# A change to a kernel

A Trainium2 kernel in raw Bass. Each change is traced through the code before it is run; then its result is given, and at the end why.

## The inputs

From the reference program:

~~~python
kernel_name = 'mk_xattn_seq_d1_seqx_r8_1af5b7'
_drawn_inputs = setup_inputs
def setup_inputs(seed: int=0):
    np.random.seed(seed)
    _w = jnp.asarray
    def _rec_inputs():
        import jax
        import jax.numpy as jnp
        _rk = jax.random.key(seed)
        x = -0.0002928 + 1 * jax.random.normal(jax.random.fold_in(_rk, 1), (16, 100, 128), jnp.float32)
        _lenS = 100 - jax.random.randint(jax.random.fold_in(_rk, 7), (16,), 0, max(1, 100 // 4) + 1, jnp.int32)
        _lenS2 = 1444 - jax.random.randint(jax.random.fold_in(_rk, 8), (16,), 0, max(1, 1444 // 4) + 1, jnp.int32)
        _ctx_1024P = jax.random.normal(jax.random.fold_in(_rk, 11), (16, 16, 128), jnp.float32)
        _ctx_1024c = jax.random.dirichlet(jax.random.fold_in(_rk, 511), 0.3 * jnp.ones((16,), jnp.float32), (16, 1444))
        _ctx_1024t = jnp.einsum('bsk,bkd->bsd', _ctx_1024c, _ctx_1024P)
        _ctx_1024t = _ctx_1024t * jax.lax.rsqrt(jnp.mean(jnp.square(_ctx_1024t)) + 1e-12) * 0.953939
        ctx_1024 = -1.39393e-06 + 0.999914 * (_ctx_1024t + 0.3 * jax.random.normal(jax.random.fold_in(_rk, 611), (16, 1444, 128), jnp.float32))
        return (x, ctx_1024)
    x, ctx_1024 = _rec_inputs()
    def _L0_xattn_setup():
        import jax, jax.numpy as jnp
        import numpy as np
        NUM_HEADS = 16
        NEG = jnp.float32(-2 ** 32 + 1)
        key = jax.random.key(seed)
        ks = jax.random.split(key, 6)
        B, S, D = (2, 256, 128)
        init = (2.0 / (D + D)) ** 0.5
        return {'queries': jax.random.normal(ks[0], (B, S, D), jnp.float32), 'keys': jax.random.normal(ks[1], (B, S, D), jnp.float32), 'values': jax.random.normal(ks[2], (B, S, D), jnp.float32), 'Wq': jax.random.normal(ks[3], (D, D), jnp.float32) * init, 'bq': jnp.zeros((D,), jnp.float32), 'Wk': jax.random.normal(ks[4], (D, D), jnp.float32) * init, 'bk': jnp.zeros((D,), jnp.float32), 'Wv': jax.random.normal(ks[5], (D, D), jnp.float32) * init, 'bv': jnp.zeros((D,), jnp.float32)}
    _L0_xattn_all = _L0_xattn_setup()
    _L0_xattn_in = {k: v for k, v in _L0_xattn_all.items() if k in ('Wq', 'bq', 'Wk', 'bk', 'Wv', 'bv')}
    del _L0_xattn_all
    return {'x': x, 'ctx_1024': ctx_1024, 'L0_xattn_Wq': _L0_xattn_in['Wq'], 'L0_xattn_bq': _L0_xattn_in['bq'], 'L0_xattn_Wk': _L0_xattn_in['Wk'], 'L0_xattn_bk': _L0_xattn_in['bk'], 'L0_xattn_Wv': _L0_xattn_in['Wv'], 'L0_xattn_bv': _L0_xattn_in['bv']}
def setup_inputs(seed=0):
    import zlib
    import numpy as np
    out = dict(_drawn_inputs(seed))
    spreads = {'L0_xattn_bq': (0.0, 0.8), 'L0_xattn_bk': (0.0, 2.0), 'L0_xattn_bv': (0.0, 0.1)}
    factors = {}
    for name, (base, spread) in spreads.items():
        noise = np.random.default_rng([zlib.crc32(name.encode()), seed]).standard_normal(out[name].shape)
        drawn = base * np.exp(spread * noise) if base else spread * noise
        out[name] = jnp.asarray(drawn.astype(out[name].dtype))
    for name, factor in factors.items():
        out[name] = (out[name] * factor).astype(out[name].dtype)
    return out
~~~

## The kernel

This version passes the check below. Parts that the changes do not touch are left out, as marked.

~~~python
from contextlib import ExitStack
import concourse.bass as bass
from concourse import mybir
F32 = mybir.dt.float32
F32R = mybir.dt.float32r
I32 = mybir.dt.int32
ALU = mybir.AluOpType
ACT = mybir.ActivationFunctionType
AX = mybir.AxisListType
P = 128
BANK = 512
SLOTS = 4
HEADS = 16
QUAD = 4
PAIR = 2
VCOLS = 32
TILE = 128
SCORE_SLOTS = 3
PROB_SLOTS = 8
LEAD = 2
BOUND_LIMIT = 60.0
DEN_FLOOR = 1e-30
WARM_UPS = 9
NEG = float(2 ** 32)
def attention(
    nc: bass.Bass,
# ... lines 27 to 36 left out
):
    B, SQ, D = x.shape
    SK = ctxT.shape[2]
    DH = D // HEADS
    SCALE = 1.0 / DH ** 0.5
    KT = -(-SK // P)
    SKP = KT * P
    QUADS = HEADS // QUAD
    PAIRS = HEADS // PAIR
    HALVES = 2
    HALF_PAIRS = PAIRS // HALVES
    HALF_QUADS = QUADS // HALVES
    UNITS = KT * HALVES
    TILES = P // TILE
    TILE_HEADS = QUAD // TILES
    TCOLS = TILE_HEADS * SQ
    QCOLS = QUAD * SQ
    PCOLS = PAIR * SQ
    VW = D + 1
    VGROUP = 3
    VGROUPS = KT // VGROUP
    KCHUNKS = SKP // BANK
    QB = 4
    QGROUPS = B // QB
    assert D == P and DH * QUAD == 32 and VGROUP * VW <= BANK and HALF_PAIRS * VCOLS == P
    assert UNITS % SCORE_SLOTS == 0 and UNITS % PROB_SLOTS == 0 and B % 2 == 0 and B % QB == 0
    assert LEAD * HALF_QUADS == VGROUPS
    assert QB * SQ <= BANK and 2 * QB * SQ <= SK and QGROUPS <= QUADS and QCOLS <= BANK and HALVES * PCOLS <= BANK
    KPIECES = 2
    Q_BANKS = (0, 5, 6, 7)
    K_BANKS = (1, 2, 3)
    V_BANKS = (0, 1, 2, 3)
    Q_SPREAD_BANK = 4
    K_SPREAD_BANKS = (4, 5, 6, 7)
    assert SLOTS * DH == 32 and TILES in (1, HALF_QUADS) and HALF_QUADS * QCOLS == HALF_PAIRS * PCOLS
    REPLICAS = SLOTS * QUADS
    Q_HIGH, Q_LOW, K_HIGH, K_LOW = range(4)
    ctx = ExitStack()
    with ctx:
        def sb(name, shape, dt=F32):
            return ctx.enter_context(nc.sbuf_tensor(name, shape, dt))
        def sem(name):
            return ctx.enter_context(nc.semaphore(name))
# ... lines 80 to 82 left out
        wk_mixed = sb("wk_mixed", [P, D])
# ... lines 84 to 91 left out
        keyT = sb("keyT", [P, 2, SKP])
        queryT = sb("queryT", [P, B * SQ])
        query_rep = sb("query_rep", [P, QUADS, B * SQ], F32R)
        query_bd = sb("query_bd", [P, 2, QUADS, TCOLS], F32R)
# ... lines 96 to 99 left out
        k_parts = sb("k_parts", [P, 2, QUADS, SKP], F32R)
# ... lines 101 to 105 left out
        probs = sb("probs", [P, PROB_SLOTS, HALF_QUADS, QCOLS])
# ... lines 107 to 131 left out
        psum = ctx.enter_context(nc.psum_tensor("psum", [P, SCORE_SLOTS * HALF_QUADS + 2, BANK], F32))
        scores_ps = psum[:, 0:SCORE_SLOTS * HALF_QUADS, :].rearrange("p (a b) c -> p a b c", b=HALF_QUADS)
        o_ps = psum[:, SCORE_SLOTS * HALF_QUADS, :]
        work_ps = psum[:, SCORE_SLOTS * HALF_QUADS + 1, :]
# ... lines 136 to 163 left out
        first_projected = sem("first_projected")
        first_evacuated = sem("first_evacuated")
        work_filled = sem("work_filled")
# ... lines 167 to 179 left out
        o_copied = sem("o_copied")
# ... lines 181 to 207 left out
        FIRST_WORKS = KCHUNKS + VGROUPS + KCHUNKS
        WORKS = VGROUPS + 1 + KCHUNKS
        def works_before(b):
            if isinstance(b, int) and b == 0:
                return 0
            skipped = KCHUNKS if isinstance(b, int) and b == B - 1 else 0
            return FIRST_WORKS + WORKS * (b - 1) - skipped
        def pairs_loop(eng, first, last, body):
            with nc.Fori(0, (last - first) // 2, engines=[eng.engine], hint_back_edge=True) as i:
                for k in range(2):
                    body(first + k + 2 * i, (first + k) % 2)
        def general_path(eng, body, after=lambda: None):
            eng.wait_ge(path_chosen, 1)
            passed = eng.value_load(bounded[0:1, 0:1], min_val=0, max_val=B)
            with eng.If(passed < B):
                with nc.Fori(0, B, engines=[eng.engine]) as b:
                    body(b)
                after()
        def row(ap, b):
            return ap[b] if isinstance(b, int) else ap[bass.ds(b, 1)].rearrange("a p n -> (a p) n")
        def x_rows(b):
            return x_sb[:, b, :] if isinstance(b, int) else x_sb[:, bass.ds(b, 1), :].rearrange("q a d -> q (a d)")
        block = ctx.enter_context(nc.Block())
        @block.sync
        def _(sp):
            def load_keys(b, parity):
                sp.dma_start(keyT[:, parity, 0:SK], row(ctxT, b)).then_inc(key_loaded[parity], 16)
            def replicate(parity, source, slots):
                for t in range(QUADS):
                    for s in slots:
                        sp.dma_start(k_parts[s:P:SLOTS, parity, t, 0:SK].bitcast(F32),
                                     source[t:P:QUADS, :].bitcast(F32)).then_inc(k_replicated, 16)
            def spread_keys(b, parity):
                sp.wait_ge(k_high_ready, b + 1)
                replicate(parity, k_high, (0, 2))
                sp.wait_ge(k_low_ready, b + 1)
                replicate(parity, k_low, (1, 3))
            def store(b):
                sp.wait_ge(out_ready, b + 1)
                sp.dma_start(row(out, b), x_rows(b)).then_inc(out_stored, 16)
            sp.dma_start(wk_sb[:], Wk).then_inc(wk_loaded, 16)
            for c in range(KCHUNKS):
                end = min((c + 1) * BANK, SK)
                sp.dma_start(keyT[:, 0, c * BANK:end], ctxT[0][:, c * BANK:end]
                             ).then_inc(first_keys_loaded[c], 16)
            sp.dma_start(wv_sb[:, 0:D], Wv).then_inc(wv_loaded, 16)
            sp.dma_start(bv_sb[:], bv.to_broadcast([P, D])).then_inc(wv_loaded, 16)
            load_keys(1, 1)
            sp.dma_start(x_sb[:], x.rearrange("b q d -> q b d")).then_inc(x_loaded, 16)
            for ready, count, source, slots in ((q_relued, 2 * QGROUPS, q_high, (0, 1)), (q_split, 3, q_low, (2, 3))):
                sp.wait_ge(ready, count)
                for t in range(QUADS):
                    for n in slots:
                        sp.dma_start(
                            query_rep[n:P:SLOTS, t, :].rearrange("p (g n) -> p g n", n=QB * SQ).bitcast(F32),
                            source[t:P:QUADS].bitcast(F32)).then_inc(q_replicated, 16)
            sp.wait_ge(first_evacuated, KCHUNKS + VGROUPS)
            load_keys(2, 0)
            sp.wait_ge(first_q_selected, 1)
            sp.wait_ge(q_replicated, 16 * REPLICAS)
            spread_keys(1, 1)
            sp.wait_ge(work_filled, KCHUNKS + VGROUPS)
            load_keys(3, 1)
            sp.wait_ge(scores_ready, UNITS)
            spread_keys(2, 0)
            def batch(b, parity, load=True, spread=True):
                if load:
                    sp.wait_ge(work_filled, works_before(b) + WORKS - 1)
                    load_keys(b + 3, 1 - parity)
                store(b - 1)
                if spread:
                    sp.wait_ge(scores_ready, UNITS * (b + 1))
                    spread_keys(b + 2, parity)
            pairs_loop(sp, 1, B - 3, batch)
            batch(B - 3, (B - 3) % 2, load=False)
            store(B - 3)
            store(B - 2)
            store(B - 1)
            sp.wait_ge(out_stored, 16 * B)
            def general(b):
                sp.dma_start(x_rows(b), row(x, b)).then_inc(g_loaded, 16)
                sp.dma_start(keyT[:, 0, 0:SK], row(ctxT, b)).then_inc(g_loaded, 16)
                sp.wait_ge(g_out_made, b + 1)
                sp.dma_start(row(out, b), g_out[:]).then_inc(g_stored, 16)
            general_path(sp, general, lambda: sp.wait_ge(g_stored, 16 * B))
        @block.gpsimd
        def _(pool):
# ... lines 295 to 310 left out
            pool.wait_ge(mask_step, 1 + QUAD)
            nc.gpsimd.memset(keyT[:, :, SK:SKP], 0.0).then_inc(pads_zeroed, 1)
            nc.gpsimd.memset(wv_sb[:, D:VW], 1.0).then_inc(pads_zeroed, 1)
            nc.gpsimd.memset(ident[:], 0.0).then_inc(ident_ready, 1)
# ... lines 315 to 318 left out
            nc.gpsimd.memset(values[:, 0, :, :, PAIR * DH + 1:], 0.0).then_inc(values_zeroed, 1)
            nc.gpsimd.memset(k_parts[:, :, :, SK:SKP].bitcast(F32), 0.0).then_inc(pads_zeroed, 1)
            pool.wait_ge(q_projected, QGROUPS)
            nc.gpsimd.memset(values[:, 1, :, :, PAIR * DH + 1:], 0.0).then_inc(values_zeroed, 1)
        @block.scalar
        def _(act):
# ... lines 325 to 333 left out
            def relu_queries(g):
                act.wait_ge(q_projected, g + 1)
                for target in (queryT[:, g * QB * SQ:(g + 1) * QB * SQ], q_high[:, g, :]):
                    nc.scalar.activation(target, psum[:, Q_BANKS[g], 0:QB * SQ], ACT.Relu, bias=bq_sb[:]
                                         ).then_inc(q_relued, 1)
# ... lines 339 to 356 left out
            def batch(b, parity):
                for u in range(UNITS):
                    act.wait_ge(scores_ready, UNITS * b + u + 1)
                    if not isinstance(b, int) or b > 0 or u >= PROB_SLOTS:
                        act.wait_ge(pv_done, UNITS * b + u + 1 - PROB_SLOTS)
                    nc.scalar.activation(probs[:, u % PROB_SLOTS], scores_ps[:, u % SCORE_SLOTS, :, 0:QCOLS],
                                         ACT.Exp, scale=SCALE).then_inc(probs_ready, 1)
# ... lines 364 to 366 left out
            def general(b):
                with nc.Fori(0, HEADS, engines=[act.engine]) as h:
                    n = b * HEADS + h
                    act.wait_ge(g_masked, 4 * n + 4)
                    nc.scalar.activation(g_scores[:, 0:SK], g_scores[:, 0:SK], ACT.Exp, bias=g_stat[:, 1:2],
                                         accum_out=g_stat[:, 2:3]).then_inc(g_exped, 1)
            general_path(act, general)
        @block.tensor
        def _(pe):
            def work(index):
                if not isinstance(index, int) or index > 0:
                    pe.wait_ge(work_free, index)
            def project_keys(bank, parity, c, part, parts):
                end = min((c + 1) * BANK, SK)
                step = BANK // parts
                at, to = c * BANK + part * step, min(c * BANK + (part + 1) * step, end)
                return nc.tensor.matmul(bank[:, at - c * BANK:to - c * BANK], wk_mixed[:], keyT[:, parity, at:to],
                                        start=True, stop=True)
            def project_values(bank, parity, g, n):
                kt = g * VGROUP + n
                return nc.tensor.matmul(bank[:, n * VW:(n + 1) * VW], keyT[:, parity, kt * P:(kt + 1) * P],
                                        wv_sb[:], start=True, stop=True)
            def transpose_outputs():
                for n in range(HALVES * PAIR):
                    mm = nc.tensor.transpose(work_ps[0:SQ, n * P:(n + 1) * P], o_sb[:, n * SQ:(n + 1) * SQ],
                                             ident[:])
                return mm
            def prepare(b, parity, k, piece, index):
                if k == 0 and piece == 0:
                    pe.wait_ge(key_loaded[parity], 8 * (b - parity) + 16 * parity)
                if piece == 0:
                    work(index)
                if k < KCHUNKS:
                    mm = project_keys(work_ps, parity, k, piece, KPIECES)
                else:
                    mm = project_values(work_ps, parity, k - KCHUNKS, piece)
                if piece == (KPIECES if k < KCHUNKS else VGROUP) - 1:
                    mm.then_inc(work_filled, 1)
            def scores(b, parity, u):
                kt, half = divmod(u, HALVES)
                if isinstance(b, int) and b == 0:
                    if u == 0:
                        pe.wait_ge(first_k_spread, QUADS)
                        pe.wait_ge(first_q_spread, TILE_HEADS)
                    elif u == LEAD:
                        pe.wait_ge(first_k_spread, KCHUNKS * QUADS)
                elif u == 0:
                    pe.wait_ge(k_replicated, 16 * REPLICAS * b)
                    pe.wait_ge(qbd_ready, b)
                if not isinstance(b, int) or b > 0 or u >= SCORE_SLOTS:
                    pe.wait_ge(probs_ready, UNITS * b + u + 1 - SCORE_SLOTS)
                for n in range(HALF_QUADS):
                    t = half * HALF_QUADS + n
                    mm = nc.tensor.matmul(scores_ps[:, u % SCORE_SLOTS, n, 0:QCOLS],
                                          k_parts[:, parity, t, kt * P:(kt + 1) * P],
                                          query_bd[:, parity, t, :], start=True, stop=True)
                mm.then_inc(scores_ready, 1)
            def value_products(b, parity, u):
                kt, half = divmod(u, HALVES)
                if u == 0:
                    pe.wait_ge(v_ready, (KT + 1) * (b + 1))
                    if not isinstance(b, int) or b > 0:
                        pe.wait_ge(o_copied, b)
                pe.wait_ge(probs_ready, UNITS * b + u + 1)
                for c in range(HALF_PAIRS):
                    n, off = divmod(c * PCOLS, QCOLS)
                    mm = nc.tensor.matmul(
                        o_ps[c * VCOLS:(c + 1) * VCOLS, half * PCOLS:(half + 1) * PCOLS],
                        values[:, parity, kt, half * HALF_PAIRS + c, :],
                        probs[:, u % PROB_SLOTS, n, off:off + PCOLS],
                        start=(u == 0), stop=(kt == KT - 1), skip_group_check=True)
                mm.then_inc(pv_done, 1)
            OUTPUTS, NEXT, AFTER = (-1, 0, 0), 1, 2
            K, V = 0, KCHUNKS
            def key_pieces(k, ahead):
                return tuple((k, piece, ahead) for piece in range(KPIECES))
            def value_pieces(k):
                return tuple(((k, piece, NEXT),) for piece in range(VGROUP))
            FIRST_SIDE_WORK = (
                ((), key_pieces(K, NEXT), (), key_pieces(K + 1, NEXT), (), key_pieces(K + 2, NEXT), ()),
                ((), *value_pieces(V), (), (), ()),
                ((), *value_pieces(V + 1), (), *value_pieces(V + 2)[:2]),
                (value_pieces(V + 2)[2], (), *value_pieces(V + 3), key_pieces(K, AFTER),
                 key_pieces(K + 1, AFTER) + key_pieces(K + 2, AFTER)),
            )
            SIDE_WORK = (
                ((), *value_pieces(V), (), (OUTPUTS,), ()),
                ((), *value_pieces(V + 1), (), (), key_pieces(K, AFTER)),
                ((), *value_pieces(V + 2), (), (), key_pieces(K + 1, AFTER)),
                ((), *value_pieces(V + 3), (), (), key_pieces(K + 2, AFTER)),
            )
            GROUP = UNITS // len(SIDE_WORK)
            assert GROUP * len(SIDE_WORK) == UNITS and GROUP <= PROB_SLOTS and GROUP + 1 == len(SIDE_WORK[0])
            def batch(b, parity, first=False, last=False, keys=True):
                used = works_before(b)
                side = FIRST_SIDE_WORK if first else SIDE_WORK
                def side_work(steps):
                    nonlocal used
                    for step in steps:
                        k, piece, ahead = step
                        if step == OUTPUTS:
                            work(used)
                            pe.wait_ge(o_copied, b)
                            transpose_outputs().then_inc(work_filled, 1)
                            used = used + 1
                        elif not last and (keys or ahead == NEXT):
                            prepare(b + ahead, (parity + ahead) % 2, k, piece, used)
                            if piece == (KPIECES if k < KCHUNKS else VGROUP) - 1:
                                used = used + 1
                size = GROUP // 2 if last else GROUP
                for start in range(0, UNITS, size):
                    for u in range(start, start + size):
                        group, n = divmod(u, GROUP)
                        if n == 0:
                            side_work(side[group][0])
                        if u + LEAD < UNITS:
                            scores(b, parity, u + LEAD)
                        elif not last:
                            scores(b + 1, 1 - parity, u + LEAD - UNITS)
                        side_work(side[group][1 + n])
                    if last and start == UNITS // 2:
                        check_batches(used)
                    if last and start == UNITS // 2 + size:
                        count_batches()
                    for u in range(start, start + size):
                        value_products(b, parity, u)
                return used
            def check_batches(used):
                pe.wait_ge(selectors_ready, 1)
                work(used)
                pe.wait_ge(bound_made, B)
                nc.tensor.matmul(work_ps[0:B, 0:HEADS], bound_terms[:], head_sum[:], start=True, stop=True)
                pe.wait_ge(kept_counted, B)
                nc.tensor.matmul(work_ps[0:B, HEADS:HEADS + 1], kept_keys[:], ones[:, 0:1],
                                 start=True, stop=True).then_inc(checks_summed, 1)
            def count_batches():
                pe.wait_ge(check_step, 4)
                nc.tensor.matmul(work_ps[0:1, 0:1], batch_checks[:, 3:4], ones[0:B, 0:1],
                                 start=True, stop=True).then_inc(checks_summed, 1)
            def project_queries(g):
                nc.tensor.matmul(psum[:, Q_BANKS[g], 0:QB * SQ], wq_mixed[:], xT_sb[:, g * QB * SQ:(g + 1) * QB * SQ],
                                 start=True, stop=True).then_inc(q_projected, 1)
            def first_scores(u):
                pe.wait_ge(first_evacuated, KCHUNKS + (u + 1) * HALF_QUADS)
                scores(0, 0, u)
            def select(bank, t, high, low, high_kind, low_kind):
                nc.tensor.matmul(bank, selectors[:, t, high_kind], high, start=True, stop=False)
                return nc.tensor.matmul(bank, selectors[:, t, low_kind], low, start=False, stop=True)
            pe.wait_ge(ones_ready, 1)
            for _ in range(WARM_UPS):
                nc.tensor.matmul(psum[:, Q_SPREAD_BANK, 0:P], ones[:], ones[:], start=True, stop=True)
            pe.wait_ge(wq_permuted, 1)
            pe.wait_ge(first_xT_loaded, 16)
            project_queries(0)
            pe.wait_ge(wk_permuted, 1)
            for c in range(KCHUNKS):
                pe.wait_ge(first_keys_loaded[c], 16)
                project_keys(psum[:, K_BANKS[c], :], 0, c, 0, 1).then_inc(first_projected, 1)
            pe.wait_ge(selecting, 5 + QUADS)
            pe.wait_ge(q_split, 1)
            for t in range(QUADS):
                mm = select(psum[:, Q_SPREAD_BANK, t * SQ:(t + 1) * SQ], t, q_high[:, 0, 0:SQ], q_low[:, 0, 0:SQ],
                            Q_HIGH, Q_LOW)
            mm.then_inc(first_q_selected, 1)
            pe.wait_ge(xT_loaded, 16)
            for g in range(1, QGROUPS):
# ... lines 533 to 536 left out
            for g in range(VGROUPS):
                if g > 0:
                    pe.wait_ge(first_evacuated, g)
                for n in range(VGROUP):
                    mm = project_values(psum[:, V_BANKS[g], :], 0, g, n)
                mm.then_inc(first_projected, 1)
            for c in range(KCHUNKS):
                end = min((c + 1) * BANK, SK)
# ... lines 545 to 548 left out
                for t in range(QUADS):
# ... lines 550 to 555 left out
                    select(psum[:, K_SPREAD_BANKS[t], 0:end - c * BANK], t, k_high[:, c * BANK:end],
                           k_low[:, c * BANK:end], K_HIGH, K_LOW).then_inc(first_k_selected, 1)
                if c == KCHUNKS - 2:
                    first_scores(0)
# ... lines 560 to 568 left out
            pe.wait_ge(path_chosen, 1)
            pe.wait_ge(o_copied, B)
            transpose_outputs().then_inc(work_filled, 1)
            def general(b):
                pe.wait_ge(g_loaded, 32 * (b + 1))
                for c in range(KCHUNKS):
                    nc.tensor.matmul(psum[:, c, :], wk_mixed[:], keyT[:, 0, c * BANK:(c + 1) * BANK],
                                     start=True, stop=True)
                    nc.tensor.matmul(psum[:, KCHUNKS + c, :], ones[:], keyT[:, 0, c * BANK:(c + 1) * BANK],
                                     start=True, stop=True).then_inc(g_projected, 1)
                pe.wait_ge(g_keys_made, 3 * (b + 1))
                for kt in range(KT):
                    c, n = divmod(kt, BANK // P)
                    nc.tensor.matmul(psum[:, c, n * P:(n + 1) * P], keyT[:, 0, kt * P:(kt + 1) * P],
                                     wv_sb[:, 0:D], start=True, stop=True).then_inc(g_values_projected, 1)
                with nc.Fori(0, HEADS, engines=[pe.engine]) as h:
                    n = b * HEADS + h
                    pe.wait_ge(g_prepared, 2 * (b + 1))
                    pe.wait_ge(g_query_made, n + 1)
                    for c in range(KCHUNKS):
                        mm = nc.tensor.matmul(psum[0:SQ, c, :], g_query, g_keys[:, c * BANK:(c + 1) * BANK],
                                              start=True, stop=True)
                    mm.then_inc(g_scored, 1)
                    pe.wait_ge(g_exped, n + 1)
                    for kt in range(KT):
                        c, m = divmod(kt, BANK // P)
                        mm = nc.tensor.transpose(psum[:, KCHUNKS + c, m * P:m * P + SQ],
                                                 g_scores[:, kt * P:(kt + 1) * P], ident[0:SQ, 0:SQ])
                    mm.then_inc(g_transposed, 1)
                    pe.wait_ge(g_copied, n + 1)
                    for kt in range(KT):
                        mm = nc.tensor.matmul(work_ps[0:SQ, 0:DH], g_probsT[:, kt, 0:SQ],
                                              g_values[:, kt, bass.ds(h * DH, DH)],
                                              start=(kt == 0), stop=(kt == KT - 1))
                    mm.then_inc(g_summed, 1)
            general_path(pe, general)
        @block.vector
        def _(dve):
            v = nc.vector
            def read_keys(b, c, index, before=True):
                end = min((c + 1) * BANK, SK)
                filled, free, bank = (work_filled, work_free, work_ps) if before else \
                    (first_projected, first_evacuated, psum[:, K_BANKS[c], :])
                if c == 0 and before:
                    dve.wait_ge(k_high_ready, b)
                    dve.wait_ge(k_cent_ready, b)
                dve.wait_ge(filled, index + 1)
                v.tensor_scalar(k_raw[:, c * BANK:end], bank[:, 0:end - c * BANK], bk_sb[:], None,
                                ALU.add, ALU.max, accum_out=k_chunk_max[:, c:c + 1]).then_inc(free, 1)
            def max_keys(b, parity, used, before=True):
                dve.wait_ge(work_free if before else first_evacuated, used)
                v.tensor_reduce(k_max[:, parity:parity + 1], k_chunk_max[:], AX.X, ALU.max).then_inc(k_max_ready, 1)
                dve.wait_ge(k_max_ready, 2 * b + 1)
                v.tensor_scalar(k_max[:, parity:parity + 1], k_max[:, parity:parity + 1], 0.0, None, ALU.max
                                ).then_inc(k_max_ready, 1)
                dve.wait_ge(k_max_ready, 2 * b + 2)
            def center_keys(target, parity, done):
                v.tensor_scalar(target[:, 0:SK], k_raw[:, 0:SK], 0.0, k_max[:, parity:parity + 1], ALU.max, ALU.subtract
                                ).then_inc(done, 1)
            def low_keys(done, at=slice(0, SK)):
                v.tensor_tensor(k_low[:, at], k_cent[:, at], k_high[:, at].bitcast(F32), ALU.subtract
                                ).then_inc(done, 1)
            def bound_scores(b, parity):
                at = slice(b, b + 1) if isinstance(b, int) else bass.ds(b, 1)
                v.tensor_tensor(bound_terms[:, at], k_max[:, parity:parity + 1], q_max[:, at], ALU.mult
                                ).then_inc(bound_made, 1)
            def finish_values(b, parity, g, index, before=True):
                rows = slice(g * VGROUP, (g + 1) * VGROUP)
                filled, free, bank = (work_filled, work_free, work_ps) if before else \
                    (first_projected, first_evacuated, psum[:, V_BANKS[g], :])
                dve.wait_ge(filled, index + 1)
                work = bank[:, 0:VGROUP * VW].rearrange("p (n w) -> p n w", w=VW)
                v.tensor_scalar(keep[:, rows], work[:, :, D], 0.0, None, ALU.not_equal).then_inc(keep_ready, 1)
                v.tensor_tensor(v_biased[:, g % 2], work[:, :, 0:D],
                                bv_sb[:].unsqueeze(1).to_broadcast([P, VGROUP, D]), ALU.add
                                ).then_inc(free, 1)
                dve.wait_ge(keep_ready, VGROUPS * b + g + 1)
                dve.wait_ge(free, index + 1)
                for n in range(VGROUP):
                    kt = g * VGROUP + n
                    v.tensor_scalar(values[:, parity, kt, :, 0:PAIR * DH],
                                    v_biased[:, g % 2, n].rearrange("p (a w) -> p a w", w=PAIR * DH),
                                    0.0, keep[:, kt:kt + 1], ALU.max, ALU.mult).then_inc(v_ready, 1)
            def finish_keep(b, parity):
                v.tensor_copy(values[:, parity, :, :, PAIR * DH],
                              keep[:].unsqueeze(2).to_broadcast([P, KT, PAIRS])).then_inc(v_ready, 1)
                at = slice(b, b + 1) if isinstance(b, int) else bass.ds(b, 1)
                v.tensor_reduce(kept_keys[:, at], keep[:], AX.X, ALU.add).then_inc(kept_counted, 1)
            def spread_queries(b, parity):
                src = query_rep[:, :, b * SQ:(b + 1) * SQ] if isinstance(b, int) else \
                    query_rep[:, :, bass.ds(b * SQ, SQ)]
                for t in range(QUADS):
                    ins = v.tensor_tensor(
                        query_bd[:, parity, t, :].rearrange("p (h q) -> p h q", h=TILE_HEADS),
                        src[:, t].bitcast(F32).unsqueeze(1).to_broadcast([P, TILE_HEADS, SQ]),
                        blockmask[:].unsqueeze(2).to_broadcast([P, TILE_HEADS, SQ]), ALU.mult)
                ins.then_inc(qbd_ready, 1)
            def copy_outputs(b):
                dve.wait_ge(pv_done, UNITS * (b + 1))
                v.tensor_copy(o_sb[:], o_ps[:, 0:HALVES * PCOLS]).then_inc(o_copied, 1)
            def finish_outputs(b, index):
                dve.wait_ge(work_filled, index + 1)
                t = work_ps[0:SQ, :].rearrange("q (rj c w) -> q rj c w", c=HALF_PAIRS, w=VCOLS)
                v.tensor_scalar(inv_den[:], t[:, :, :, PAIR * DH], DEN_FLOOR, None, ALU.max).then_inc(den_read, 1)
                dve.wait_ge(den_read, b + 1)
                v.reciprocal(inv_den[:], inv_den[:]).then_inc(den_inverted, 1)
                dve.wait_ge(den_inverted, b + 1)
                o = o_norm[:].rearrange("q (r c j d) -> q r c j d", r=HALVES, c=HALF_PAIRS, j=PAIR)
                t = work_ps[0:SQ, :].rearrange("q (r j c w) -> q r j c w", r=HALVES, j=PAIR, w=VCOLS)
                i = inv_den[:].rearrange("q (r j) c -> q r j c", j=PAIR)
                for j, done in ((0, o_half_normed), (1, work_free)):
                    v.tensor_tensor(o[:, :, :, j, :], t[:, :, j, :, j * DH:(j + 1) * DH],
                                    i[:, :, j, :].unsqueeze(3).to_broadcast([SQ, HALVES, HALF_PAIRS, DH]),
                                    ALU.mult).then_inc(done, 1)
                dve.wait_ge(o_half_normed, b + 1)
                dve.wait_ge(work_free, index + 1)
                at = slice(b, b + 1) if isinstance(b, int) else bass.ds(b, 1)
                v.scalar_tensor_tensor(out=x_rows(b), in0=o_norm[:], scalar=q_mask[:, at], in1=x_rows(b),
                                       op0=ALU.mult, op1=ALU.add).then_inc(out_ready, 1)
            def split_keys(b, parity, used):
                max_keys(b, parity, used)
                if isinstance(b, int) and b == 1:
                    dve.wait_ge(first_k_selected, KCHUNKS * QUADS)
                else:
                    dve.wait_ge(k_replicated, 16 * REPLICAS * (b - 1))
                center_keys(k_high, parity, k_high_ready)
                center_keys(k_cent, parity, k_cent_ready)
                dve.wait_ge(k_high_ready, b + 1)
                dve.wait_ge(k_cent_ready, b + 1)
                low_keys(k_low_ready)
            def first_batch():
                for c in range(KCHUNKS):
                    read_keys(1, c, c)
                split_keys(1, 1, KCHUNKS)
                dve.wait_ge(values_zeroed, 2)
                used = KCHUNKS
                finish_values(1, 1, 0, used)
                dve.wait_ge(mask_step, 1 + QUAD)
                dve.wait_ge(q_replicated, 16 * REPLICAS)
                spread_queries(1, 1)
                for g in range(1, VGROUPS):
# ... lines 710 to 719 left out
            def batch(b, parity, last=False, keys=True):
                used = works_before(b)
                copy_outputs(b - 1)
                if last:
                    finish_outputs(b - 1, used)
                    return used + 1
                finish_values(b + 1, 1 - parity, 0, used)
                finish_outputs(b - 1, used + 1)
                used = used + 2
                for g in range(1, VGROUPS):
                    finish_values(b + 1, 1 - parity, g, used)
                    used = used + 1
                    if g == VGROUPS - 1:
                        finish_keep(b + 1, 1 - parity)
                        spread_queries(b + 1, 1 - parity)
                        bound_scores(b + 1, 1 - parity)
                    if keys:
                        read_keys(b + 2, g - 1, used)
                        used = used + 1
                if keys:
                    split_keys(b + 2, parity, used)
            def mask_queries():
                dve.wait_ge(x_loaded, 16)
                v.tensor_reduce(q_sum[:], x_sb[:], AX.X, ALU.add).then_inc(q_masked, 1)
                dve.wait_ge(q_masked, 2)
                v.tensor_scalar(q_mask[:], q_sum[:], 0.0, None, ALU.not_equal).then_inc(q_masked, 1)
                dve.wait_ge(q_masked, 3)
            def max_queries():
                v.tensor_reduce(q_max[:], queryT[:].rearrange("p (b q) -> p b q", b=B), AX.X, ALU.max
                                ).then_inc(q_masked, 1)
                dve.wait_ge(q_masked, 1)
            def low_queries(groups, at):
                relued = queryT[:].rearrange("p (g n) -> p g n", n=QB * SQ)
                v.tensor_tensor(q_low[:, groups, at], relued[:, groups, at], q_high[:, groups, at].bitcast(F32),
                                ALU.subtract).then_inc(q_split, 1)
            def mix_columns(target, source, done):
                v.tensor_copy(target[:].rearrange("d (i t) -> d i t", t=QUADS),
                              source[:].rearrange("d (t i) -> d i t", t=QUADS)).then_inc(done, 1)
# ... lines 758 to 791 left out
            dve.wait_ge(checks_summed, 1)
            v.tensor_reduce(batch_checks[:, 0:1], work_ps[0:B, 0:HEADS], AX.X, ALU.max).then_inc(check_step, 1)
            v.tensor_scalar(batch_checks[:, 2:3], work_ps[0:B, HEADS:HEADS + 1], 0.5, None, ALU.is_ge
                            ).then_inc(check_step, 1)
# ... lines 796 to 801 left out
            dve.wait_ge(checks_summed, 2)
            v.tensor_copy(bounded[:], work_ps[0:1, 0:1]).then_inc(path_chosen, 1)
            copy_outputs(B - 1)
            finish_outputs(B - 1, used)
            def flat(ap, parts=P):
                return ap.rearrange("p (c n) -> p c n", n=BANK)
            def general(b):
# ... lines 809 to 859 left out
def kernel(**inputs):
# ... lines 861 to 876 left out
    args = [nc.dram_tensor(f"in_{name}", value.shape, mybir.dt.from_np(value.dtype), kind="ExternalInput").ap()
            for name, value in arrays.items()]
    args.append(nc.dram_tensor("out", a["x"].shape, F32, kind="ExternalOutput").ap())
# ... lines 880 to 883 left out
~~~

## The check

Each version is built for the chip and then run in the instruction-level simulator with its race detector on. The run must end, and the outputs must be finite and agree with the reference within bounds. A version can fail by a data race, a semaphore race, a deadlock, NaN or inf, wrong values, a read of memory that it has not written, or a refusal by the build. The simulator fills memory that was never written with NaN and refuses most reads of bytes that still belong to an earlier tile.

## Change 1, to the kernel above

~~~diff
--- before.py
+++ after.py
@@ -14,10 +14,10 @@
 QUAD = 4
 PAIR = 2
 VCOLS = 32
-TILE = 128
+TILE = 64
 SCORE_SLOTS = 3
-PROB_SLOTS = 8
-LEAD = 2
+PROB_SLOTS = 6
+LEAD = 3
 BOUND_LIMIT = 60.0
 DEN_FLOOR = 1e-30
 WARM_UPS = 9
@@ -60,9 +60,11 @@
     QGROUPS = B // QB
     assert D == P and DH * QUAD == 32 and VGROUP * VW <= BANK and HALF_PAIRS * VCOLS == P
     assert UNITS % SCORE_SLOTS == 0 and UNITS % PROB_SLOTS == 0 and B % 2 == 0 and B % QB == 0
-    assert LEAD * HALF_QUADS == VGROUPS
+    assert LEAD == SCORE_SLOTS and UNITS % LEAD == 0
     assert QB * SQ <= BANK and 2 * QB * SQ <= SK and QGROUPS <= QUADS and QCOLS <= BANK and HALVES * PCOLS <= BANK
-    KPIECES = 2
+    EARLY_UNITS = VGROUPS // HALF_QUADS
+    CYCLE = LEAD
+    CYCLES = UNITS // CYCLE
     Q_BANKS = (0, 5, 6, 7)
     K_BANKS = (1, 2, 3)
     V_BANKS = (0, 1, 2, 3)
@@ -272,12 +274,12 @@
             spread_keys(2, 0)
             def batch(b, parity, load=True, spread=True):
                 if load:
-                    sp.wait_ge(work_filled, works_before(b) + WORKS - 1)
+                    sp.wait_ge(work_filled, works_before(b) + VGROUPS)
                     load_keys(b + 3, 1 - parity)
-                store(b - 1)
                 if spread:
                     sp.wait_ge(scores_ready, UNITS * (b + 1))
                     spread_keys(b + 2, parity)
+                store(b - 1)
             pairs_loop(sp, 1, B - 3, batch)
             batch(B - 3, (B - 3) % 2, load=False)
             store(B - 3)
@@ -376,11 +378,9 @@
             def work(index):
                 if not isinstance(index, int) or index > 0:
                     pe.wait_ge(work_free, index)
-            def project_keys(bank, parity, c, part, parts):
+            def project_keys(bank, parity, c):
                 end = min((c + 1) * BANK, SK)
-                step = BANK // parts
-                at, to = c * BANK + part * step, min(c * BANK + (part + 1) * step, end)
-                return nc.tensor.matmul(bank[:, at - c * BANK:to - c * BANK], wk_mixed[:], keyT[:, parity, at:to],
+                return nc.tensor.matmul(bank[:, 0:end - c * BANK], wk_mixed[:], keyT[:, parity, c * BANK:end],
                                         start=True, stop=True)
             def project_values(bank, parity, g, n):
                 kt = g * VGROUP + n
@@ -391,24 +391,23 @@
                     mm = nc.tensor.transpose(work_ps[0:SQ, n * P:(n + 1) * P], o_sb[:, n * SQ:(n + 1) * SQ],
                                              ident[:])
                 return mm
-            def prepare(b, parity, k, piece, index):
-                if k == 0 and piece == 0:
+            def prepare(b, parity, k, index):
+                if k == 0:
                     pe.wait_ge(key_loaded[parity], 8 * (b - parity) + 16 * parity)
-                if piece == 0:
-                    work(index)
+                work(index)
                 if k < KCHUNKS:
-                    mm = project_keys(work_ps, parity, k, piece, KPIECES)
+                    mm = project_keys(work_ps, parity, k)
                 else:
-                    mm = project_values(work_ps, parity, k - KCHUNKS, piece)
-                if piece == (KPIECES if k < KCHUNKS else VGROUP) - 1:
-                    mm.then_inc(work_filled, 1)
+                    for n in range(VGROUP):
+                        mm = project_values(work_ps, parity, k - KCHUNKS, n)
+                mm.then_inc(work_filled, 1)
             def scores(b, parity, u):
                 kt, half = divmod(u, HALVES)
                 if isinstance(b, int) and b == 0:
                     if u == 0:
                         pe.wait_ge(first_k_spread, QUADS)
                         pe.wait_ge(first_q_spread, TILE_HEADS)
-                    elif u == LEAD:
+                    elif u == EARLY_UNITS:
                         pe.wait_ge(first_k_spread, KCHUNKS * QUADS)
                 elif u == 0:
                     pe.wait_ge(k_replicated, 16 * REPLICAS * b)
@@ -417,9 +416,11 @@
                     pe.wait_ge(probs_ready, UNITS * b + u + 1 - SCORE_SLOTS)
                 for n in range(HALF_QUADS):
                     t = half * HALF_QUADS + n
-                    mm = nc.tensor.matmul(scores_ps[:, u % SCORE_SLOTS, n, 0:QCOLS],
-                                          k_parts[:, parity, t, kt * P:(kt + 1) * P],
-                                          query_bd[:, parity, t, :], start=True, stop=True)
+                    for j in range(TILES):
+                        rows = slice(j * TILE, (j + 1) * TILE)
+                        mm = nc.tensor.matmul(scores_ps[:, u % SCORE_SLOTS, j, n * TCOLS:(n + 1) * TCOLS],
+                                              k_parts[rows, parity, t, kt * P:(kt + 1) * P],
+                                              query_bd[rows, parity, t, :], start=True, stop=True)
                 mm.then_inc(scores_ready, 1)
             def value_products(b, parity, u):
                 kt, half = divmod(u, HALVES)
@@ -429,66 +430,53 @@
                         pe.wait_ge(o_copied, b)
                 pe.wait_ge(probs_ready, UNITS * b + u + 1)
                 for c in range(HALF_PAIRS):
-                    n, off = divmod(c * PCOLS, QCOLS)
+                    n, tile = divmod(c, TILES)
                     mm = nc.tensor.matmul(
                         o_ps[c * VCOLS:(c + 1) * VCOLS, half * PCOLS:(half + 1) * PCOLS],
                         values[:, parity, kt, half * HALF_PAIRS + c, :],
-                        probs[:, u % PROB_SLOTS, n, off:off + PCOLS],
+                        probs[:, u % PROB_SLOTS, tile, n * PCOLS:(n + 1) * PCOLS],
                         start=(u == 0), stop=(kt == KT - 1), skip_group_check=True)
                 mm.then_inc(pv_done, 1)
-            OUTPUTS, NEXT, AFTER = (-1, 0, 0), 1, 2
-            K, V = 0, KCHUNKS
-            def key_pieces(k, ahead):
-                return tuple((k, piece, ahead) for piece in range(KPIECES))
-            def value_pieces(k):
-                return tuple(((k, piece, NEXT),) for piece in range(VGROUP))
-            FIRST_SIDE_WORK = (
-                ((), key_pieces(K, NEXT), (), key_pieces(K + 1, NEXT), (), key_pieces(K + 2, NEXT), ()),
-                ((), *value_pieces(V), (), (), ()),
-                ((), *value_pieces(V + 1), (), *value_pieces(V + 2)[:2]),
-                (value_pieces(V + 2)[2], (), *value_pieces(V + 3), key_pieces(K, AFTER),
-                 key_pieces(K + 1, AFTER) + key_pieces(K + 2, AFTER)),
-            )
-            SIDE_WORK = (
-                ((), *value_pieces(V), (), (OUTPUTS,), ()),
-                ((), *value_pieces(V + 1), (), (), key_pieces(K, AFTER)),
-                ((), *value_pieces(V + 2), (), (), key_pieces(K + 1, AFTER)),
-                ((), *value_pieces(V + 3), (), (), key_pieces(K + 2, AFTER)),
-            )
-            GROUP = UNITS // len(SIDE_WORK)
-            assert GROUP * len(SIDE_WORK) == UNITS and GROUP <= PROB_SLOTS and GROUP + 1 == len(SIDE_WORK[0])
+            NEXT, AFTER = 1, 2
+            OUTPUTS = (-1, 0)
+            KEYS = tuple((c, AFTER) for c in range(KCHUNKS))
+            VALUES = tuple((KCHUNKS + g, NEXT) for g in range(VGROUPS))
+            SIDE_WORK = tuple((step,) for step in VALUES + KEYS + (OUTPUTS,))
+            FIRST_SIDE_WORK = (((0, NEXT), (1, NEXT)), ((2, NEXT),), *((step,) for step in VALUES), KEYS[0:2], KEYS[2:])
+            LAST_SIDE_WORK = ((), (OUTPUTS,)) + ((),) * (CYCLES - 2)
+            assert CYCLES == len(SIDE_WORK) == len(FIRST_SIDE_WORK) == len(LAST_SIDE_WORK)
             def batch(b, parity, first=False, last=False, keys=True):
                 used = works_before(b)
-                side = FIRST_SIDE_WORK if first else SIDE_WORK
-                def side_work(steps):
+                side = FIRST_SIDE_WORK if first else LAST_SIDE_WORK if last else SIDE_WORK
+                def next_scores(u):
+                    if u < UNITS:
+                        scores(b, parity, u)
+                    elif not last:
+                        scores(b + 1, 1 - parity, u - UNITS)
+                def side_work(step):
                     nonlocal used
-                    for step in steps:
-                        k, piece, ahead = step
-                        if step == OUTPUTS:
-                            work(used)
-                            pe.wait_ge(o_copied, b)
-                            transpose_outputs().then_inc(work_filled, 1)
-                            used = used + 1
-                        elif not last and (keys or ahead == NEXT):
-                            prepare(b + ahead, (parity + ahead) % 2, k, piece, used)
-                            if piece == (KPIECES if k < KCHUNKS else VGROUP) - 1:
-                                used = used + 1
-                size = GROUP // 2 if last else GROUP
-                for start in range(0, UNITS, size):
-                    for u in range(start, start + size):
-                        group, n = divmod(u, GROUP)
-                        if n == 0:
-                            side_work(side[group][0])
-                        if u + LEAD < UNITS:
-                            scores(b, parity, u + LEAD)
-                        elif not last:
-                            scores(b + 1, 1 - parity, u + LEAD - UNITS)
-                        side_work(side[group][1 + n])
-                    if last and start == UNITS // 2:
+                    k, ahead = step
+                    if step == OUTPUTS:
+                        work(used)
+                        pe.wait_ge(o_copied, b)
+                        transpose_outputs().then_inc(work_filled, 1)
+                        used = used + 1
+                    elif keys or ahead == NEXT:
+                        prepare(b + ahead, (parity + ahead) % 2, k, used)
+                        used = used + 1
+                for cycle in range(CYCLES):
+                    units = range(cycle * CYCLE, (cycle + 1) * CYCLE)
+                    for step in side[cycle][1:]:
+                        side_work(step)
+                    for u in units:
+                        next_scores(u + LEAD)
+                    for step in side[cycle][0:1]:
+                        side_work(step)
+                    if last and cycle == CYCLES // 2:
                         check_batches(used)
-                    if last and start == UNITS // 2 + size:
+                    if last and cycle == CYCLES // 2 + 1:
                         count_batches()
-                    for u in range(start, start + size):
+                    for u in units:
                         value_products(b, parity, u)
                 return used
             def check_batches(used):
@@ -507,7 +495,8 @@
                 nc.tensor.matmul(psum[:, Q_BANKS[g], 0:QB * SQ], wq_mixed[:], xT_sb[:, g * QB * SQ:(g + 1) * QB * SQ],
                                  start=True, stop=True).then_inc(q_projected, 1)
             def first_scores(u):
-                pe.wait_ge(first_evacuated, KCHUNKS + (u + 1) * HALF_QUADS)
+                if u < EARLY_UNITS:
+                    pe.wait_ge(first_evacuated, KCHUNKS + (u + 1) * HALF_QUADS)
                 scores(0, 0, u)
             def select(bank, t, high, low, high_kind, low_kind):
                 nc.tensor.matmul(bank, selectors[:, t, high_kind], high, start=True, stop=False)
@@ -521,7 +510,7 @@
             pe.wait_ge(wk_permuted, 1)
             for c in range(KCHUNKS):
                 pe.wait_ge(first_keys_loaded[c], 16)
-                project_keys(psum[:, K_BANKS[c], :], 0, c, 0, 1).then_inc(first_projected, 1)
+                project_keys(psum[:, K_BANKS[c], :], 0, c).then_inc(first_projected, 1)
             pe.wait_ge(selecting, 5 + QUADS)
             pe.wait_ge(q_split, 1)
             for t in range(QUADS):
@@ -693,6 +682,7 @@
                     dve.wait_ge(k_replicated, 16 * REPLICAS * (b - 1))
                 center_keys(k_high, parity, k_high_ready)
                 center_keys(k_cent, parity, k_cent_ready)
+            def finish_keys(b):
                 dve.wait_ge(k_high_ready, b + 1)
                 dve.wait_ge(k_cent_ready, b + 1)
                 low_keys(k_low_ready)
@@ -700,6 +690,7 @@
                 for c in range(KCHUNKS):
                     read_keys(1, c, c)
                 split_keys(1, 1, KCHUNKS)
+                finish_keys(1)
                 dve.wait_ge(values_zeroed, 2)
                 used = KCHUNKS
                 finish_values(1, 1, 0, used)
@@ -723,21 +714,20 @@
                 if last:
                     finish_outputs(b - 1, used)
                     return used + 1
-                finish_values(b + 1, 1 - parity, 0, used)
-                finish_outputs(b - 1, used + 1)
-                used = used + 2
-                for g in range(1, VGROUPS):
-                    finish_values(b + 1, 1 - parity, g, used)
-                    used = used + 1
-                    if g == VGROUPS - 1:
-                        finish_keep(b + 1, 1 - parity)
+                finish_keys(b + 1)
+                for g in range(VGROUPS):
+                    finish_values(b + 1, 1 - parity, g, used + g)
+                    if g == 0:
                         spread_queries(b + 1, 1 - parity)
-                        bound_scores(b + 1, 1 - parity)
-                    if keys:
-                        read_keys(b + 2, g - 1, used)
-                        used = used + 1
+                finish_keep(b + 1, 1 - parity)
+                bound_scores(b + 1, 1 - parity)
+                used = used + VGROUPS
                 if keys:
+                    for c in range(KCHUNKS):
+                        read_keys(b + 2, c, used + c)
+                    used = used + KCHUNKS
                     split_keys(b + 2, parity, used)
+                finish_outputs(b - 1, used)
             def mask_queries():
                 dve.wait_ge(x_loaded, 16)
                 v.tensor_reduce(q_sum[:], x_sb[:], AX.X, ALU.add).then_inc(q_masked, 1)
~~~

### Trace

1. Hunks in order.
 - Constants: `TILE = 64` gives TILES=2, TILE_HEADS=2, TCOLS=200 (SQ=100); `PROB_SLOTS = 6`, `LEAD = 3`. `query_bd` becomes [128,2,4,200], and `probs` has 6 slots.
 - Asserts: `LEAD == SCORE_SLOTS`, `UNITS % LEAD == 0`; EARLY_UNITS=2, CYCLE=3, CYCLES=8 (KT=12, UNITS=24, SKP=1536, KCHUNKS=3, VGROUPS=4).
 - Sync: `load_keys(b + 3)` waits for `works_before(b) + VGROUPS`; `store(b - 1)` moves after `spread_keys`.
 - Tensor: whole-chunk `project_keys`, whole-group `prepare`, row-tiled `scores`, re-indexed `value_products`, new side-work tables and cycle loop, guarded `first_scores`.
 - Vector: `split_keys` loses its low part to `finish_keys`; `batch` runs values, keys, then outputs.

2. Constants and asserts. 24%3=0, 24%6=0. `TILES in (1, HALF_QUADS)` gives 2 in (1,2). CYCLES=8; SIDE_WORK has 4+3+1=8 entries, FIRST_SIDE_WORK has 2+4+2=8, LAST_SIDE_WORK has 2+6=8. The assertion holds. PSUM is still 3*2+2=8 banks. `probs` shrinks by 2*2*400*4 = 12800 bytes and `query_bd` shrinks too, so space closes.

3. Row tiles and banks. For unit u, `for n ... for j`: tile j uses `rows` 0:64 or 64:128 and writes bank `scores_ps[:, slot, j]`, columns n*200 to (n+1)*200. The Trainium skill's PSUM page says two TensorE writes from different row tiles into one bank collide. Tile 0 always writes bank 2*slot and tile 1 bank 2*slot+1, so no bank gets both tiles. Column blocks n=0 and n=1 of one bank come from the same row tile. Each is a complete start/stop product; the second start clears bits, not data. This closes. The next full-array user of these banks is the general path, after the normal batches.

4. Does the mask split heads correctly? With TILE=64, row p belongs to slot p%4 of a head row, p//4; DH=8, and four heads make 32 rows times four slots = 128. Rows 0:64 are heads 0,1 and 64:128 heads 2,3 of a quad. `query_bd` has TILE_HEADS=2 blocks and `blockmask` must be 1 for p//32 mod 2. Its declaration and build are in omitted lines; printed use is `blockmask[:].unsqueeze(2).to_broadcast([P, TILE_HEADS, SQ])`, so the printed use follows TILE_HEADS. The passing assert admits TILES=HALF_QUADS, and `first_q_spread, TILE_HEADS` is already parameterised; the omitted producers cannot be read here.

5. Head to column in `value_products`. Half has quads n=0,1 and pair c of 4. Head pair c: quad c//2, pair c%2 in the quad. The quad's heads 0,1 are in tile 0 and 2,3 in tile 1. `n, tile = divmod(c, 2)` reads `probs[..., tile, n*200:(n+1)*200]`, PCOLS=200=TCOLS. The score write put quad n, tile j at bank j columns n*200. It matches. Exp reads all [128,2,400], all columns written, and the slot is copied with the same shape.

6. Score slots with LEAD 3. `scores(u+3)` waits `probs_ready >= 24b+u+3+1-3 = 24b+u+1`. In cycle 0, scores 3,4,5 wait for probs 1,2,3, made from scores 0..2 issued before. Exp for unit u waits `pv_done >= u+1-6`. Exp 0..2 wait nothing in batch 0. Cycle 1: scores 6 wait probs 4; Exp 3 needs no pv. Scores 8 wait probs 6, Exp 5, no wait. Cycle 2: scores 9 wait probs 7, Exp 6 waits pv 1, from cycle 0's products, issued already. Scores 11 wait Exp 8, pv 3, issued in cycle 0. General: Exp u needs pv u-5, and scores u+3 in cycle k (up to u=3k+2) need Exp 3k+2, needing pv 3k-3, from cycle k-2 at most. No deadlock.

7. Batch 0 start. The caller is omitted; three prior scores units 0,1,2 are needed. `first_scores(u)` now has `if u < EARLY_UNITS`, meaning it will be called for u=2 too by an unchanged `range(LEAD)`-like loop or equivalent in lines 560 to 568. Unit 2 in `scores` hits `u == EARLY_UNITS`: `first_k_spread >= 12`. That wait covers unit 2's kt=1, and its banks are 4,5. Banks 4-7 are `K_SPREAD_BANKS`; all their evacuations are counted by first_k_spread, and unit 2 waits for all 12. Units 0,1 use banks 0-3, guarded by `first_evacuated` 3+2 and 3+4, the V banks. Q banks 5,6,7 were used before the key spreads. Unit 0 in chunk c = KCHUNKS-2 is the printed `first_scores(0)`; unit 1 must be placed in the omitted lines. If unit 2 were called inside the c loop it would deadlock, but the omitted lines did not change and the diff carries no hunk there, so a LEAD-driven loop after the loop is the consistent reading; not settled by printed text.

8. Work order, batch 0 on PE. Side tuples: cycle 0 `((0,NEXT),(1,NEXT))`: step 1 first, `side[cycle][1:]` is (1,NEXT), and runs before `side[cycle][0:1]`, that is (0,NEXT). So does key chunk 1 fill work index 0 and chunk 0 work index 1, while DVE reads `read_keys(1, c, c)` in order 0,1,2?

9. Follow it. `side[cycle][1:]` for cycle 0 executes `prepare(1, 1, 1, used)`, with used = 0: chunk 1 goes into `work_ps` first, `work_filled` becomes 1. Then after scores 3..5, `prepare(1, 1, 0, 1)` waits `work_free >= 1` and writes chunk 0. DVE: `for c in range(KCHUNKS): read_keys(1, c, c)`: c=0 waits `work_filled >= 1` and reads `bank[:, 0:512]` into `k_raw[:, 0:512]`. It gets chunk 1's projection in chunk 0's place, and c=1 gets chunk 0's. Keys 0..511 and 512..1023 of batch 1 would be swapped.

10. Further, `prepare(1,1,1,0)` has k=1, so `if k == 0: pe.wait_ge(key_loaded[parity], ...)` is not met before it. Chunk 1 reads `keyT[:, 1, 512:1024]`, written by `load_keys(1, 1)` on the sync queue incrementing `key_loaded[1]`. Is there another printed wait by PE on that load? PE waits `first_keys_loaded[c]` (parity 0) and `xT_loaded`, neither this one. For batch 1, the wait is 8*(1-1)+16=16 on key_loaded[1], met only in the later prepare of k=0. DVE or ACT chains: `q_replicated` lies behind `load_keys(1,1)` on the same queue, but nothing that PE waits for before this read follows a wait on `q_replicated`. No printed line orders PE's read after the load's landing. So the access is unordered: a data race under the detector, met before the swapped values matter.

11. Check the same reversal in other entries. Cycle 6, `KEYS[0:2]` = (0,AFTER),(1,AFTER): chunk 1 of batch 2 runs first again, without key_loaded[0]; `KEYS[2:]` has one. SIDE_WORK entries are single, so [1:] is empty and order is V, K, outputs: matching DVE's values, keys, outputs. LAST_SIDE_WORK entry `(OUTPUTS,)` at cycle 1 matches `finish_outputs(b-1, used)`. So the fault is confined to batch 0. An intended reading in which `[1:]` continues the previous cycle does not rescue it: cycle 0 has none earlier.

12. Remaining places. Sync load b+3 after works_before(b)+4: the four value works of batch b+1 read keyT parity 1-parity, and the b+3 load overwrites the same parity; keys of b+1 were projected in batch b-1. Sound. Store after spread: `out_ready` needs only DVE. k_high: center in `split_keys` waits k_replicated; `finish_keys(b+1)` at the start of the next DVE batch writes k_low, after the same k_replicated wait for its previous readers, since `spread_keys` low is within that count of 16*16 per batch. Spread waits `k_low_ready` b+1; first deferred batch 2 is finished in `batch(1)` after `copy_outputs(0)`, which needs pv 24; PE batch 0 needs scores for batch 1 only. No cycle. `bound_scores` uses k_max[parity], unchanged in meaning.

13. `finish_keys` in batch b+1 versus `read_keys` k_raw: `read_keys` c=0 waits `k_high_ready, b` and `k_cent_ready, b`; k_cent's next write by `center_keys` follows `low_keys` on DVE, and `k_replicated` for that spread came after `k_low_ready`, so it is ordered.

14. Weighing. The unawaited read of `keyT[:, 1, 512:1024]` by the first `prepare` in batch 0 comes first: the load's completion semaphore is never waited on by then. The detector flags it whatever the schedule unless an omitted line orders PE behind `key_loaded[1]`; then the swapped chunks would give wrong values for batch 1 (a consistent key permutation would hurt, since values are not permuted). The forecast is a data race on `keyT`, with wrong values as the runner-up.

Verdict before the run: it fails with a data race (chance of passing: 4 in 100).

### Result

The version failed with a data race.

~~~text
RaceCondition: Single-core race (core 0)
READ(keyT) without proper synchronization with prior op WRITE(keyT) that updates odd_keys_loaded to 16, but this READ only waited on odd_keys_loaded >= 0. The prior op is SDMA packets on HWDGE queue of SP (qSPDynamicHW) engines 0,1,2,3,4,5,6,7,8,9,10,11,12,13,14,15 (#6 on engine 0).
Prior Instruction I-58 :  SP DMACopy out=[dt.float32@keyT_set+1536:[[3072, 128], [1, 1444]]] in=[dt.float32@in_ctxT_set+184832:[[1444, 128], [1, 1444]]] queue=qSPDynamicHW mode=Copy oob_is_err=True cce_op=AluOpType.bypass single_packet=False ant_dge_precooked=True  update:S[odd_keys_loaded]+=16
Current Instruction I-943 :  PE Matmult out=[dt.float32@psum_set+3584:[[4096, 128], [1, 512]]] in=[dt.float32@keyT_set+2048:[[3072, 128], [1, 512]], dt.float32@wk_mixed_set:[[128, 128], [1, 128]]] start_tensor_calc=True stop_tensor_calc=True tile_size=(128, 128) tile_position=(0, 0)  update:S[work_filled]++1
~~~

## Trying a fix

Steps 8 to 11 already found this fault: I-943 is `prepare(1, 1, 1, 0)`, reading `keyT_set+2048`, chunk 1 of parity 1, while I-58 needs `odd_keys_loaded` 16 and PE waited for 0. Each pair must run in its written order, in cycle 6 too.

~~~diff
--- before.py
+++ after.py
@@ -467,9 +467,9 @@
                 for cycle in range(CYCLES):
                     units = range(cycle * CYCLE, (cycle + 1) * CYCLE)
-                    for step in side[cycle][1:]:
+                    for step in side[cycle][:-1]:
                         side_work(step)
                     for u in units:
                         next_scores(u + LEAD)
-                    for step in side[cycle][0:1]:
+                    for step in side[cycle][-1:]:
                         side_work(step)
                     if last and cycle == CYCLES // 2:
~~~

The first entry of a pair now precedes the scores and the last follows them, so chunk 0 takes the `key_loaded` wait before chunk 1 is read, and the work order equals that of `read_keys`. Single entries keep their place, and the number of works stays 10 in batch 0. The load is issued early and DVE frees the bank without these scores, so no deadlock is expected. The left-out call for score unit 2 and the left-out mask remain the main risk. Chance of passing: 77 in 100.

The patched version passed the check.

The run confirms both pairs in written order; the patched version was not run on a chip. The patch cures the fault: the wait and both chunk positions change, with no semaphore added. It gives up nothing of the change, since one step of each pair still precedes the scores. The same two lines mend cycle 6, and no run tested that place alone. The forecast's two left-out risks did not show. One wording above is wrong: I-58 does not need a count of 16. Its completion raises `odd_keys_loaded` to 16, and the reader has to wait for that.

## Why change 1 failed

The deciding rule comes from the code: only the step with `k == 0` waits for the load, so it must be the first step to read a batch's keys. Before the change, `key_pieces(K, NEXT)` ran first and in order, which protected the load wait and matched `read_keys`.

A chip would be harmed: the Trainium skill's DMA page makes the completion semaphore the ordering available, so bytes from before the load can be read. The swap misplaces key chunks whatever the timing (not run).

The trace in hindsight. Steps 9 and 10 decided it, and they hold. Step 2 is false: "2*2*400*4 = 12800 bytes" is 6400. Step 12 is false: "`out_ready` needs only DVE"; `finish_outputs` also does `dve.wait_ge(work_filled, index + 1)`, raised by PE. Step 11's "confined to batch 0" holds for where the steps are issued, but `KEYS[0:2]` there swapped batch 2's chunks too.

Step 4 left the mask's build open and step 7 guessed at the omitted calls of `first_scores`. The patched version keeps both unchanged, so its run settles them for the simulator. Step 7's "inside the c loop it would deadlock" is too broad: a call in the last pass, after that pass's selections are issued, need not deadlock. Step 14's reservation about an omitted line is settled by the message.

To carry over. When side work is regrouped into tuples and played in slices, run every tuple of more than one step by hand: the step that alone carries the load wait must come before every other step that reads that load, and the consumer must read the chunks in the order in which they are produced.
